# A change to a kernel

A Trainium2 kernel in raw Bass. Each change is traced through the code before it is run; then its result is given, and at the end why.

## The inputs

From the reference program:

~~~python
kernel_name = 'mk_xattn_ffn_d1_seqx_r4_72ed70'
~~~

The reference program's inputs, by name, type and shape:

~~~text
x: float32 [2, 1024, 256]
ctx_1024: float32 [2, 154, 256]
L0_xattn_Wq: float32 [256, 256]
L0_xattn_bq: float32 [256]
L0_xattn_Wkv: float32 [256, 512]
L0_xattn_bkv: float32 [512]
L0_xattn_Wo: float32 [256, 256]
L0_xattn_bo: float32 [256]
L0_ffn_Wg: float32 [256, 8]
L0_ffn_bg: float32 [8]
L0_ffn_W1: float32 [8, 256, 1024]
L0_ffn_b1: float32 [8, 1024]
L0_ffn_W2: float32 [8, 1024, 256]
L0_ffn_b2: float32 [8, 256]
~~~

## The kernel

This version passes the check below. Parts that the changes do not touch are left out, as marked.

~~~python
import math
from contextlib import ExitStack
import numpy as np
import concourse.bass as bass
from concourse import mybir
P = 128
B, NQ, NK, D = 2, 1024, 154, 256
H, DH = 16, 16
E, F = 8, 1024
NT = B * NQ // P
DC = D // P
FC = F // P
NP = H // 2
KW = 160
EXT = 2 * P
LIST = B * NQ + P
NBLK = (2 * B * NQ - E) // P + E
SPARE = NBLK - 2 * B * NQ // P
XROWS = E * LIST + SPARE * P
# ... lines 20 to 26 stand in the diff
EPS = 1e-5
KINK = NQ - NK
SX, SW = 2.0**8, 2.0**8
SCALE = 1 / math.sqrt(DH)
SQ, SK = 2.0**6 * SCALE, 2.0**8
S_SCORE = 2.0**14
S_ROW = 2.0**6
S_H = 2.0**6
SLOPES = [2.0 ** (-8.0 * (h + 1) / H) for h in range(H)]
R_BIAS, R_MAX, R_END = 48, 50, 64
C_ID = 0
C_IOTA = C_ID + P
C_BLK = C_IOTA + E
C_HALF = C_BLK + NBLK
C_MINUS = C_HALF + 1
# ... lines 42 to 48 stand in the diff
N_KEYS = 352
# ... lines 50 to 55 stand in the diff
def constants():
    c = np.zeros((P, C_END), np.float32)
    c[:, C_ID:C_ID + P] = np.eye(P)
    k = np.arange(NK)
    c[:, C_IOTA:C_IOTA + E] = np.arange(E)
    c[:, C_LE:C_LE + E * E] = np.tril(np.ones((E, E))).reshape(-1)
# ... lines 62 to 67 stand in the diff
    c[:, C_MASK + 2] = r < NK - 96
    c[:, C_MASK + 3] = (r >= 64) & (r < 64 + NK - 96)
    for hh in range(2):
        for p in range(NP):
            c[hh * NP + p, C_SLOPE:C_SLOPE + NK] = -SLOPES[2 * p + hh] * S_ROW * k
    h = np.zeros((P, H_END), np.float16)
    h[:, H_ID:H_ID + P] = np.eye(P)
# ... lines 75 to 81 stand in the diff
        low = np.minimum(k[None, :], u[:, None])
        kink[:, n * N_KEYS:n * N_KEYS + NK] = low
        kink[:, n * N_KEYS + 2 * P:n * N_KEYS + N_KEYS] = low[:, 0:96]
    for p in range(NP):
        even, odd = (2 * SLOPES[2 * p + n] * S_SCORE for n in range(2))
# ... lines 87 to 96 left out
    k_row = np.full((1, B * NP * NK), S_SCORE, np.float16)
    return {"c32": c, "c16": h, "kink": kink, "ids": ids, "q_rows": q_rows, "k_row": k_row}
def laid_out(a):
    def rows(w):
        return w.reshape(DC, P, -1).transpose(1, 0, 2).reshape(P, -1)
    def by_head(w):
        return w.reshape(-1, NP, 2, DH).transpose(0, 2, 3, 1).reshape(w.shape[0], D)
    def spread(v):
        return np.broadcast_to(v.reshape(1, -1), (P, v.size))
    wk, wv = a["L0_xattn_Wkv"][:, 0:D], a["L0_xattn_Wkv"][:, D:2 * D]
    bk, bv = a["L0_xattn_bkv"][0:D], a["L0_xattn_bkv"][D:2 * D]
# ... lines 108 to 114 stand in the diff
    for half in (0, 64):
        last[:, half:half + NK - 96] = ctx[:, 96:NK]
    pack_a = np.concatenate([rows(by_head(wk)), by_head(bk[None])[0].reshape(2, P).T, spread(by_head(bq[None])[0]), by_key(ext)], axis=1)
    pack_v = np.concatenate([rows(wv), spread(bv), by_key(last)], axis=1)
    pack_o = np.concatenate([rows(a["L0_xattn_Wo"]), rows(a["L0_ffn_Wg"]), spread(a["L0_ffn_bg"]),
                             a["L0_ffn_b1"].reshape(E * FC, P).T, spread(a["L0_xattn_bo"])], axis=1)
    heads = lambda v: v.reshape(NP, 2, DH).transpose(1, 0, 2).reshape(H, DH)
# ... lines 122 to 125 left out
def program(nc, x, w1, w2, bias2, pack_a, wq, pack_v, pack_o, b_qk, c32_in, c16_in, kink_in, ids_in, q_rows, k_row, out):
    f32, f16, i32, u32 = mybir.dt.float32, mybir.dt.float16, mybir.dt.int32, mybir.dt.uint32
# ... lines 128 to 132 left out
    kd = nc.dram_tensor("kd", [2, R_MAX, NP, B, NK], f16, kind="Internal").ap()
    qd = nc.dram_tensor("qd", [4, 2, R_END, NP, P], f16, kind="Internal").ap()
# ... lines 135 to 137 left out
    with ExitStack() as ctx:
        def sb(name, shape, dt):
            return ctx.enter_context(nc.sbuf_tensor(name, shape, dt))
        def sem(name):
            return ctx.enter_context(nc.semaphore(name))
        c32 = sb("c32", [P, C_END], f32)
        c16 = sb("c16", [P, H_END], f16)
# ... lines 145 to 147 left out
        late = sb("late", [P, O_END], f32)
# ... lines 149 to 151 left out
        cnt_f = sb("cnt_f", [P, 4, E], f32)
        cnt_i = sb("cnt_i", [P, 3, E], i32)
        ident = c32[:, C_ID:C_ID + P]
        ident16 = c16[:, H_ID:H_ID + P]
        tri16 = c16[:, H_TRI:H_TRI + P]
        one16 = c16[:, H_ONE:H_ONE + P]
        wos = late[:, O_W:O_W + 512].rearrange("p (c n) -> p c n", c=DC)
# ... lines 159 to 165 stand in the diff
            at[0] += n
            assert at[0] <= 11616
            return area[:, at[0] - n:at[0]]
        kk_w, kink_w, qs_w = words(2560), words(K_END // 2), words(2048)
        ptu_w, ptt_w, xr_w = words(2048), words(1024), words(2048)
        kk = kk_w.bitcast(f16).rearrange("p (b n k) -> p b n k", b=B, n=NP)
        kinks = kink_w.bitcast(f16)
        qs = qs_w.bitcast(f16).rearrange("p (s n t) -> p s n t", s=4, n=NP)
        ptu = ptu_w.rearrange("p (v k) -> p v k", v=4)
        ptt = ptt_w.rearrange("p (s k) -> p s k", s=2)
        xr = xr_w.rearrange("p (s d) -> p s d", s=8)
# ... lines 177 to 185 left out
        xn2 = sb("xn2", [P, D], f32)
# ... lines 187 to 190 left out
        mx = sb("mx", [P, H], f32)
        nb16 = sb("nb16", [P, 32], f16)
        nbT = sb("nbT", [P, 2, 32], f16)
        rec = sb("rec", [P, H], f32)
        lg = sb("lg", [P, E], f32)
        m8 = sb("m8", [P, E], f32)
        e8 = sb("e8", [P, E], f32)
        mi = sb("mi", [P, E], u32)
        oh = sb("oh", [P, 2, E], f32)
        ohr = sb("ohr", [P, 2, E], f32)
# ... lines 201 to 214 stand in the diff
        xn = region(E - 1, 0)[:, 512:768]
        xnT = region(E - 1, 0)[:, 768:1024]
        q16 = region(E - 1, 0)[:, 1024:1536].bitcast(f16).rearrange("p (s a n) -> p s a n", s=2, a=2)
        vv = region(E - 1, 1).rearrange("p (b h k d) -> p b h k d", b=B, h=H, k=2)
# ... lines 219 to 235 stand in the diff
        o_ps, q_ps, misc = ps[:, 5, :], ps[:, 6, :], ps[:, 7, :]
# ... lines 237 to 249 stand in the diff
        s = type("Sems", (), S)
        def wait(eng, semaphore, value):
            if not isinstance(value, int) or value > 0:
                eng.wait_ge(semaphore, value)
        def wait_alone(eng, semaphore, value):
# ... lines 255 to 283 left out
        def experts(eng, t, n):
            first = max(t, 0) if isinstance(t, int) else t
# ... lines 286 to 290 left out
        def blocks(step, eng, first, ahead=None, size=4):
# ... lines 292 to 309 left out
        def _(sp):
# ... lines 311 to 326 left out
            def write_q(t):
                k = t % 4
                parts = qd[k, :, 0:48].rearrange("h (a d) n t -> (d n) a h t", a=3)
                q_init_or_read(t)
                sp.wait_ge(s.q_hi, t + 1)
                for a in (0, 2):
                    sp.dma_start(parts[:, a], q16[:, t % 2, 0, :].rearrange("p (h t) -> p h t", h=2)).then_inc(S[f"qd_w{k}"], 16)
                sp.wait_ge(s.q_lo, t + 1)
                sp.dma_start(parts[:, 1], q16[:, t % 2, 1, :].rearrange("p (h t) -> p h t", h=2)).then_inc(S[f"qd_w{k}"], 16)
# ... lines 336 to 338 left out
            def read_q(t):
# ... lines 340 to 344 left out
                sp.dma_start(qs[:, k, :, :], qd[k].rearrange("h r n t -> (h r) n t")).then_inc(S[f"q_in{k}"], 16)
            def write_m(t):
                sp.wait_ge(s.nbT_d, t + 1)
                if t >= 2:
                    sp.wait_ge(S[f"m_in{(t - 2) % 4}"], 16 * ((t - 2) // 4 + 1))
                sp.dma_start(md[t % 2], nbT[:, t % 2, :]).then_inc(S[f"md_w{t % 2}"], 16)
            def read_m(t):
# ... lines 352 to 361 stand in the diff
                         q_rows.rearrange("(o r) k -> o (r k)", o=1).to_broadcast([8, 16 * NP * P])).then_inc(s.q_init, 16)
            sp.dma_start(v_sb, pack_v).then_inc(s.v_in, 16)
            load_x(2)
            sp.dma_start(c16[:], c16_in).then_inc(s.c16_in, 16)
            sp.dma_start(ids[:], ids_in).then_inc(s.c16_in, 16)
            sp.wait_ge(s.z_kk, 1)
            for hh in range(2):
# ... lines 369 to 387 stand in the diff
                if b == 0:
                    read_q(0)
            for u in range(2):
                load_w(u)
            load_x(3)
            sp.dma_start(late[:], pack_o).then_inc(s.o_in, 16)
            def turn(i):
                f1, f2, sc, mt, b1, b2 = stages(i)
# ... lines 396 to 434 left out
        def _(pool):
            pool.memset(vt[:, :, :, DH], 1.0).then_inc(s.z_vt, 1)
            pool.memset(vv.rearrange("p b h k d -> p (b h k d)"), 0.0).then_inc(s.z_vv, 1)
            pool.memset(nb16[:], 0.0).then_inc(s.z_nb, 1)
            pool.memset(pad_rows[:], 0.0).then_inc(s.z_pad, 1)
            pool.memset(cum[:], 0.0).then_inc(s.z_cum, 1)
            pool.wait_ge(s.c_in, 16)
            pool.wait_ge(s.z_cum, 1)
            def pad_ids():
# ... lines 444 to 463 stand in the diff
                pool.tensor_tensor(sel[:], oh[:, 0, :], oh[:, 1, :], ALU.add).then_inc(s.sel_d, 1)
                pool.wait_ge(s.sel_d, t + 1)
                wait(pool, s.cum_d, t)
                pool.tensor_tensor(cum[:, (t + 1) % 2, :], cum[:, t % 2, :], sel[:], ALU.add).then_inc(s.cum_d, 1)
            def weights_of(t, q):
# ... lines 469 to 486 left out
            def dispatch(t, q):
# ... lines 488 to 490 left out
                for c in range(2):
                    pool.indirect_dma_start(
                        out=xlist, out_offset=bass.IndirectOffsetOnAxis(ap=pos[:, q, c:c + 1], axis=0),
                        in_=rows[:, q, :].bitcast(i32), in_offset=None).then_inc(S[f"scat{q}"], 16)
            def turn(i):
                f1, f2, sc, mt, b1, b2 = stages(i)
                if b2 is not None and b2 > 0:
                    dispatch(b2 - 1, (b2 - 1) % 2)
                if b2 is not None:
# ... lines 500 to 510 stand in the diff
                turn(i)
            dispatch(NT - 1, (NT - 1) % 2)
            pool.wait_ge(s.x2_out, 16 * NT)
            def add_block(t, slot):
                wait_alone(pool, s.y_done, t + 1)
# ... lines 516 to 523 left out
        def _(act):
# ... lines 525 to 535 left out
            def exps(t, k):
                act.wait_ge(s.st_ps, NS * t + k + 1)
                wait(act, s.pv_d, 4 * (t - 1) + k)
                dst = ptt[:, t % 2, :] if k == 0 else ptu[:, k - 1, :]
                nc.scalar.activation(dst, ps[:, 3 + (NS * t + k) % 2, :], ACT.Exp, scale=1.0 / S_SCORE).then_inc(s.p_done, 1)
            def values():
                act.wait_ge(s.z_vv, 1)
                for n in range(3 * B):
# ... lines 544 to 548 left out
                    if r == 0:
                        nc.scalar.copy(to[:, :, 0, 0, 0:17], even).then_inc(s.v_done, 1)
                    elif r == 1:
                        nc.scalar.activation(to[:, :, 0, 1, 0:17], even, ACT.Copy, scale=m[0]).then_inc(s.v_done, 1)
                        nc.scalar.activation(to[:, :, 1, 0, 0:17], odd, ACT.Copy, scale=m[1]).then_inc(s.v_done, 1)
                    else:
                        for par in range(2):
                            nc.scalar.activation(to[:, par::2, 1, 1, 0:17], odd[:, par::2], ACT.Copy, scale=m[2 + par]).then_inc(s.v_done, 1)
# ... lines 557 to 576 stand in the diff
                    exps(mt, 1)
                if b1 is not None:
                    act.wait_ge(s.oT_ps, b1 + 1)
                    wait(act, s.pr_ps, b1)
                    nc.scalar.copy(oT[:], misc[:, 0:D]).then_inc(s.oT_d, 1)
                if mt is not None:
                    exps(mt, 2)
                if b2 is not None:
                    act.wait_ge(s.nm_d, b2 + 1)
                    wait(act, s.tail_d, 3 * b2)
                    nc.scalar.activation(e8[:], m8[:], ACT.Exp, bias=small[:, 0:1], accum_out=small[:, 1:2]).then_inc(s.e8_d, 1)
                if i == -3:
                    values()
                for u in units[0:1]:
                    split_w_hi(u)
# ... lines 592 to 600 stand in the diff
            def query(t):
                act.wait_ge(s.q_ps, t + 1)
# ... lines 603 to 614 stand in the diff
            nc.scalar.activation(warm[:], c32[:, C_HALF:C_HALF + 1], ACT.Gelu_apprx_tanh)
            act.wait_ge(s.sched_done, 2)
            act.wait_ge(s.o_in, 16)
            def copy_rows(t, par):
                act.wait_ge(s.xT_ps_d, t + 1)
                wait(act, s.h_ps_d, 2 * (t - 1))
                nc.scalar.copy(xT[par], xT_ps[par]).then_inc(s.xT_done, 1)
            def gelu_block(t, e, par):
                for m in range(2):
                    act.wait_ge(s.h_ps_d, 2 * t + m + 1)
                    wait(act, s.hh_lo, 2 * (t - 1))
                    for f in range(4):
                        c = 4 * m + f
                        last = nc.scalar.activation(h32[par][:, c * P:(c + 1) * P], h_ps[par][m][:, f * P:(f + 1) * P],
# ... lines 629 to 637 left out
        def _(dve):
            def norm1(t):
                dve.wait_ge(S[f"x_in{t % 8}"], 16 * (t // 8 + 1))
                dve.bn_stats(st1[:], xr[:, t % 8, :]).then_inc(s.st1_d, 1)
                dve.wait_ge(s.st1_d, t + 1)
                wait(dve, s.xn_d, t)
                dve.bn_aggr(mv1[:], st1[:]).then_inc(s.mv1_d, 1)
                dve.wait_ge(s.mv1_d, t + 1)
                dve.tensor_scalar(rs1[:, 0:1], mv1[:, 1:2], EPS, 1.0, ALU.add, ALU.mult).then_inc(s.ve1_d, 1)
            def query_lo(t):
                dve.wait_ge(s.q_hi, t + 1)
                dve.scalar_tensor_tensor(out=q16[:, t % 2, 1, :], in0=q_ps[:, D:2 * D], scalar=SQ, in1=q16[:, t % 2, 0, :],
# ... lines 650 to 656 stand in the diff
            dve.wait_ge(s.wkb_d, 1)
            dve.tensor_reduce(wkb.rearrange("p c (h n) -> p (c h) n", h=2), prod.rearrange("p (g d n) -> p g n d", g=4, d=DH),
                              AX.X, ALU.add).then_inc(s.wkb_d, 1)
            dve.wait_ge(s.bqk_in, 16)
            dve.tensor_tensor(fold[:, 0:DH], bk16[:, 0:DH], bk16[:, DH:2 * DH], ALU.mult).then_inc(s.fold_d, 1)
            dve.wait_ge(s.fold_d, 1)
            dve.tensor_reduce(fold[:, DH:DH + 1], fold[:, 0:DH], AX.X, ALU.add).then_inc(s.fold_d, 1)
            dve.wait_ge(s.fold_d, 2)
            dve.tensor_scalar(fold[:, DH + 1:DH + 2], fold[:, DH:DH + 1], S_ROW * SCALE, None, ALU.mult).then_inc(s.fold_d, 1)
            dve.wait_ge(s.fold_d, 3)
# ... lines 667 to 691 stand in the diff
                                         op0=ALU.mult, op1=ALU.subtract).then_inc(S[f"w_lo{u % NSTAGE}"], 1)
            def values():
                dve.wait_ge(s.v_in, 16)
                dve.wait_ge(s.z_vt, 1)
                for n in range(3 * B):
                    r, b = n // B, n % B
                    dve.wait_ge(s.v_ps, B * (r + 1))
# ... lines 699 to 701 left out
            def maxima(t, g):
                first, n = GROUPS[g]
                dve.wait_ge(s.s_ps, NG * t + g + 1)
                dve.tensor_reduce(mx[:, first:first + n], ps[:, (NG * t + g) % 3, 0:n * KW].rearrange("p (h k) -> p h k", h=n)[:, :, 0:NK],
                                  AX.X, ALU.max).then_inc(s.mx_d, 1)
            def turn(i):
                f1, f2, sc, mt, b1, b2 = stages(i)
# ... lines 709 to 719 stand in the diff
                    dve.reciprocal(rec[:], ov[:, :, DH]).then_inc(s.rec_d, 1)
                    dve.wait_ge(s.rec_d, b1 + 1)
                    wait(dve, s.oT_ps, b1)
                    dve.tensor_tensor(o32[:].rearrange("p (h d) -> p h d", h=H), ov[:, :, 0:DH],
                                      rec[:].unsqueeze(2).to_broadcast([P, H, DH]), ALU.mult).then_inc(s.o_norm, 1)
                if b2 is not None:
                    dve.wait_ge(s.lg_ps, b2 + 1)
# ... lines 727 to 732 left out
                    dve.tensor_scalar(small[:, 0:1], m8[:, 0:1], -1.0, None, ALU.mult).then_inc(s.nm_d, 1)
                    wait(dve, s.tail_d, 3 * b2)
                    dve.max_index(mi[:], m8[:], lg[:]).then_inc(s.mi_d, 1)
                    dve.wait_ge(s.mi_d, b2 + 1)
                    wait(dve, s.sel_d, b2)
                    wait(dve, s.ohr_d, b2)
                    dve.tensor_tensor(oh[:], c32[:, C_IOTA:C_IOTA + E].unsqueeze(1).to_broadcast([P, 2, E]),
# ... lines 740 to 746 stand in the diff
                if sc is not None:
                    maxima(sc, 4)
                for u in units[0:1]:
                    split_w_lo(u)
                if b1 is not None:
                    dve.wait_ge(s.pr_ps, b1 + 1)
# ... lines 753 to 755 left out
                if sc is not None:
                    maxima(sc, 5)
                if b1 is not None:
                    dve.wait_ge(s.st2_d, b1 + 1)
                    wait(dve, s.xn2_d, b1)
                    dve.bn_aggr(mv2[:], st2[:]).then_inc(s.mv2_d, 1)
                if sc is not None:
# ... lines 763 to 769 stand in the diff
                if sc is not None:
                    dve.wait_ge(s.nb_d, sc + 1)
                    wait(dve, S[f"md_w{sc % 2}"], 16 * (sc // 2))
                    dve.transpose(nbT[:, sc % 2, :], nb16[:]).then_inc(s.nbT_d, 1)
# ... lines 774 to 819 left out
            def split_h(t, m, par):
                cols = slice(m * 512, (m + 1) * 512)
# ... lines 822 to 860 left out
        def _(pe):
            def mm(out_, lhsT, rhs, start, stop, skip=False):
                return nc.tensor.matmul(out_, lhsT, rhs, start=start, stop=stop, skip_group_check=skip)
            THREE = ((0, 0), (0, 1), (1, 0))
            def turn_normed(t):
                pe.wait_ge(s.xn_d, t + 1)
                wait(pe, s.q_lo, t)
                for c in range(DC):
                    last = nc.tensor.transpose(q_ps[:, c * P:(c + 1) * P], xn[:, c * P:(c + 1) * P], ident)
                last.then_inc(s.xnT_ps, 1)
            def query(t):
                pe.wait_ge(s.xnT_d, t + 1)
                for hh in range(2):
                    for c in range(DC):
# ... lines 875 to 900 stand in the diff
                at_ = 2 * N_KEYS + (3 * p + n) * P
                return kinks[:, at_:at_ + P]
            def scores(t, g):
# ... lines 904 to 910 stand in the diff
                if g == 0:
                    pe.wait_ge(S[f"q_in{slot}"], 16 * (t // 4 + 1))
                wait(pe, s.mx_d, seq - 2)
# ... lines 914 to 927 stand in the diff
                seq = NS * t + k
                if k == 0:
                    pe.wait_ge(S[f"m_in{slot}"], 16 * (t // 4 + 1))
                wait(pe, s.p_done, seq - 1)
                keys = None if kink is None else kinks[:, kink * N_KEYS:(kink + 1) * N_KEYS]
                bank = ps[:, 3 + seq % 2, :]
                for n in range(NP if k == 0 else 4):
                    if k == 0:
                        p = n
                        dst = bank[64 * (p % 2):64 * (p % 2) + 64, p // 2 * P:(p // 2 + 1) * P]
                        w, extra = kk[:, b, p, 2 * P:2 * KW], ((2, 96),)
                    else:
                        p, c = 2 * (k - 1) + n // 2, n % 2
                        dst = bank[:, n * P:(n + 1) * P]
                        w, extra = kk[:, b, p, c * P:(c + 1) * P], (((0, 0), (1, 0)), ((0, P), (1, P), (2, 224)))[c]
                    last = mm(dst, w, qs[:, slot, p, :], True, kink is None, True)
                    if kink is not None:
                        width = 64 if k == 0 else P
                        for m, o in extra:
                            last = mm(dst, keys[:, o:o + width], diagonal(p, m), False, (m, o) == extra[-1], True)
                last.then_inc(s.st_ps, 1)
            def mix(t, g):
# ... lines 950 to 955 left out
                for k2 in range(2):
                    for j in range(4):
                        p, hh = 2 * g + j // 2, j % 2
                        if hh and k2:
                            moving = ptt[:, t % 2, p // 2 * P:(p // 2 + 1) * P]
                        else:
                            n = 2 * (p % 2) + (hh or k2)
                            moving = ptu[:, g, n * P:(n + 1) * P]
                        last = mm(o_ps[32 * j:32 * j + 32, g * P:(g + 1) * P], vv[:, b, 4 * g + j, k2, :], moving, k2 == 0, k2 == 1, True)
                last.then_inc(s.pv_d, 1)
            def turn(i):
# ... lines 967 to 976 stand in the diff
                    wait(pe, s.ohr_d, b2)
                    for c in range(DC):
                        last = nc.tensor.transpose(misc[:, c * P:(c + 1) * P], xn2[:, c * P:(c + 1) * P], ident)
                    last.then_inc(s.x2T_ps, 1)
                if b1 is not None:
                    pe.wait_ge(s.oe_d, b1 + 1)
                    for g in range(4):
                        last = nc.tensor.transpose(o_ps[:, g * P:(g + 1) * P], o_sb[:, g * P:(g + 1) * P], ident)
# ... lines 985 to 987 left out
                if b2 is not None:
                    pe.wait_ge(s.x2T_d, b2 + 1)
                    for c in range(DC):
                        last = mm(misc[:, 256:256 + E], x2T[:, c * P:(c + 1) * P], wgs[:, c, :], c == 0, c == 1)
# ... lines 992 to 994 left out
                if b1 is not None:
# ... lines 996 to 998 left out
                    for c in range(DC):
                        last = nc.tensor.transpose(misc[:, c * P:(c + 1) * P], o32[:, c * P:(c + 1) * P], ident)
# ... lines 1001 to 1010 left out
                if b1 is not None:
                    pe.wait_ge(s.oT_d, b1 + 1)
                    if b1 == 0:
                        pe.wait_ge(s.o_in, 16)
                        pe.wait_ge(s.bo_lo, 1)
# ... lines 1016 to 1024 stand in the diff
                    transposed(mt, 4)
                    mix(mt, 1)
                    mix(mt, 2)
                if b2 is not None:
                    pe.wait_ge(s.sel_d, b2 + 1)
                    wait(pe, s.cum_d, b2)
# ... lines 1031 to 1048 left out
            def turn_rows(t, slot):
                pe.wait_ge(S[f"xt_in{slot}"], per_block(t, slot) + 16)
                wait(pe, s.xT_done, t - 1)
                for n in range(4):
                    last = nc.tensor.transpose(xT_ps[slot % 2][:, n * P:(n + 1) * P], xt[slot][:, n * P:(n + 1) * P], ident16)
                last.then_inc(s.xT_ps_d, 1)
            def up(t, f, w1e, par):
# ... lines 1056 to 1059 left out
                for c in range(DC):
                    for a, z in THREE:
                        last = mm(h_ps[par][m][:, (f % 4) * P:(f % 4 + 1) * P], w1e[:, a, c * F + f * P:c * F + (f + 1) * P],
# ... lines 1063 to 1066 left out
            def down(t, c, w2e, par):
# ... lines 1068 to 1072 left out
                last = mm(y_ps[par][:, 0:D], hh_[par][:, 1, c * P:(c + 1) * P], w2e[:, 2 * c * D:(2 * c + 1) * D], False, c == FC - 1)
# ... lines 1074 to 1106 left out
~~~

## The check

Each version is built for the chip and then run in the instruction-level simulator with its race detector on. The run must end, and the outputs must be finite and agree with the reference within bounds. A version can fail by a data race, a semaphore race, a deadlock, NaN or inf, wrong values, a read of memory that it has not written, or a refusal by the build. The simulator fills memory that was never written with NaN and refuses most reads of bytes that still belong to an earlier tile.

## Change 1, to the kernel above

~~~diff
--- before.py
+++ after.py
@@ -20,7 +20,7 @@
 ROW = 2 * D + 8
 UNITS = E * 4
 FIRST, LAST = -4, NT + 2
-GROUPS = [(0, 3), (3, 3), (6, 3), (9, 3), (12, 2), (14, 2)]
+GROUPS = [(0, 3), (3, 3), (6, 2), (8, 3), (11, 3), (14, 2)]
 NG = len(GROUPS)
 NS = 5
 NSTAGE = 4
@@ -42,7 +42,8 @@
 C_MASK = C_MINUS + 1
 C_SLOPE = C_MASK + 4
 C_LE = C_SLOPE + NK
-C_END = C_LE + E * E
+C_ROW = C_LE + E * E
+C_END = C_ROW + 1
 H_ID, H_TRI, H_ONE = 0, P, 2 * P
 H_BASE, H_SMALL = 3 * P, 3 * P + E
 H_END = H_SMALL + P
@@ -50,6 +51,7 @@
 K_END = 2 * N_KEYS + NP * 3 * P
 A_WK, A_BK, A_BQ = 0, 512, 514
 A_CTX, A_END = 770, 770 + DC * B * EXT
+A_ONE = A_CTX + DC * EXT
 V_W, V_B, V_CTX, V_END = 0, 512, 768, 768 + DC * B * P
 O_W, O_WG, O_BG, O_B1, O_BO = 0, 512, 528, 536, 600
 O_END = O_BO + D
@@ -62,6 +64,7 @@
     c[:, C_BLK:C_BLK + NBLK] = np.arange(NBLK)
     c[:, C_HALF] = -0.5
     c[:, C_MINUS] = -1.0
+    c[1, C_ROW] = -1.0
     r = np.arange(P)
     c[:, C_MASK] = r < NK - P
     c[:, C_MASK + 1] = r >= KW - P
@@ -75,7 +78,7 @@
     h[:, H_TRI:H_TRI + P] = np.triu(np.ones((P, P)), 1)
     h[:, H_ONE:H_ONE + P] = 1.0
     h[0, H_BASE:H_BASE + E] = np.arange(E) * LIST
-    h[0, H_SMALL:H_SMALL + P] = 2.0**-7
+    h[0:2, H_SMALL:H_SMALL + P] = 2.0**-7
     kink = np.zeros((P, K_END), np.float16)
     for n in range(2):
         u = np.maximum((NQ // P - 2 + n) * P + np.arange(P) - KINK, 0)
@@ -108,7 +111,7 @@
     bq = a["L0_xattn_bq"]
     ctx = a["ctx_1024"]
     def by_key(keys):
-        return keys.reshape(B, -1, DC, P).transpose(3, 2, 0, 1).reshape(P, -1)
+        return keys.reshape(B, -1, DC, P).transpose(3, 0, 2, 1).reshape(P, -1)
     ext, last = np.zeros((B, EXT, D), np.float32), np.zeros((B, P, D), np.float32)
     ext[:, 0:NK] = ctx
     ext[:, KW:EXT] = ctx[:, 0:96]
@@ -159,7 +162,7 @@
         wgs = late[:, O_WG:O_WG + 16].rearrange("p (c n) -> p c n", c=DC)
         bg_bc = late[:, O_BG:O_BG + E]
         b1T = late[:, O_B1:O_B1 + E * FC]
-        bo_row = late[0:1, O_BO:O_BO + D]
+        bo_row = late[0:2, O_BO:O_BO + D]
         area = sb("area", [P, 11616], f32)
         at = [0]
         def words(n):
@@ -201,14 +204,14 @@
         pos = sb("pos", [P, 2, 2], i32)
         sel = sb("sel", [P, E], f16)
         cum = sb("cum", [P, 2, E], f16)
-        st1, mv1, rs1 = sb("st1", [P, 6], f32), sb("mv1", [P, 2], f32), sb("rs1", [P, 2], f32)
-        st2, mv2, rs2 = sb("st2", [P, 6], f32), sb("mv2", [P, 2], f32), sb("rs2", [P, 2], f32)
+        st1, mv1, rs1 = sb("st1", [P, 6], f32), sb("mv1", [P, 2], f32), sb("rs1", [P, 3], f32)
+        st2, mv2, rs2 = sb("st2", [P, 6], f32), sb("mv2", [P, 2], f32), sb("rs2", [P, 3], f32)
         ysb = [o32, xn2]
         wsel = sb("wsel", [P, 4, 2], f32)
         row_id = sb("row_id", [P, 4], i32)
         warm = sb("warm", [P, 1], f32)
         bk16, fold = sb("bk16", [H, 2 * DH], f32), sb("fold", [H, DH + 2], f32)
-        bo_hl = sb("bo_hl", [1, 2, D], f16)
+        bo_hl = sb("bo_hl", [2, D], f16)
         def region(e, half):
             return wts[:, e, 2 * half:2 * half + 2, :].rearrange("p a k -> p (a k)").bitcast(f32)
         wq_sb = region(E - 1, 0)[:, 0:512].rearrange("p (c n) -> p c n", c=DC)
@@ -219,17 +222,18 @@
         early = wts[:, E - 2, :, :].rearrange("p a k -> p (a k)").bitcast(f32)
         a_sb = early[:, 0:A_END]
         wk_sb = a_sb[:, A_WK:A_WK + 512].rearrange("p (c n) -> p c n", c=DC)
-        ctxT = a_sb[:, A_CTX:A_END].rearrange("p (c b k) -> p c b k", c=DC, b=B)
+        ctxT = a_sb[:, A_CTX:A_END].rearrange("p (b c k) -> p b c k", c=DC, b=B)
         v_sb = early[:, A_END:A_END + V_END]
         wv_sb = v_sb[:, V_W:V_W + 512].rearrange("p (c n) -> p c n", c=DC)
-        ctxL = v_sb[:, V_CTX:V_END].rearrange("p (c b k) -> p c b k", c=DC, b=B)
+        ctxL = v_sb[:, V_CTX:V_END].rearrange("p (b c k) -> p b c k", c=DC, b=B)
         prod = early[:, A_END + V_END:A_END + V_END + 512]
         wkb = early[:, A_END + V_END + 512:A_END + V_END + 544].rearrange("p (c n) -> p c n", c=DC)
         bk_s = early[:, A_END + V_END + 544:A_END + V_END + 546]
-        k32 = ptu_w[:, 0:616].rearrange("p (h k) -> p h k", h=2)
-        k16 = ptu_w[:, 616:1232].bitcast(f16).rearrange("p (a h k) -> p a h k", a=2, h=2)
-        kb32 = ptu_w[0:H, 1232:1540]
-        kb16 = ptu_w[0:H, 1540:1848].bitcast(f16).rearrange("p (a k) -> p a k", a=2)
+        bo16 = early[0:2, A_END + V_END + 546:A_END + V_END + 546 + D // 2].bitcast(f16)
+        k32 = ptu_w[:, 0:616].rearrange("p (b h k) -> p b h k", b=B, h=2)
+        k16 = ptu_w[:, 616:1232].bitcast(f16).rearrange("p (b a h k) -> p b a h k", b=B, a=2, h=2)
+        kb32 = ptu_w[0:H, 1232:1540].rearrange("p (b k) -> p b k", b=B)
+        kb16 = ptu_w[0:H, 1540:1848].bitcast(f16).rearrange("p (b a k) -> p b a k", b=B, a=2)
         slope = ptu_w[0:H, 1848:1848 + NK]
         vt = ptt_w[:, 0:3 * H * 17].rearrange("p (s h d) -> p s h d", s=3, h=H)
         ps = ctx.enter_context(nc.psum_tensor("ps", [P, 8, 512], f32))
@@ -237,13 +241,13 @@
         h_ps = [[ps[:, 2 * n + m, :] for m in range(2)] for n in range(2)]
         y_ps = [ps[:, 4, :], ps[:, 5, :]]
         xT_ps = [ps[:, 6, :].bitcast(f16)[:, 0:512], ps[:, 7, :].bitcast(f16)[:, 0:512]]
-        S = {n: sem(n) for n in """c_in c16_in a_in wq_in v_in o_in bqk_in kink_in q_init z_kk z_vv z_vt z_pad z_nb z_cum padid list_init
-            fold_d wkb_d bks_d k_ps kb_ps k32_d k_hi k_lo kb_d kb_hi kb_lo kd_w kk_in0 kk_in1 v_ps vt_d v_done
+        S = {n: sem(n) for n in """c_in c16_in a_in0 a_in1 wq_in v_in o_in bqk_in kink_in q_init z_kk z_vv z_vt z_pad z_nb z_cum padid list_init
+            fold_d wkb_d bks_d k_ps kb_ps k32_d k_hi k_lo kb_d kb_hi kb_lo kd_w0 kd_w1 kk_init kk_in0 kk_in1 v_ps vt_d v_done
             x_in0 x_in1 x_in2 x_in3 x_in4 x_in5 x_in6 x_in7 x2_out
-            w_stage0 w_stage1 w_stage2 w_stage3 w_hi w_lo0 w_lo1 w_lo2 w_lo3 bo_hi bo_lo
-            st1_d mv1_d ve1_d rstd1 xn_d xnT_ps xnT_d q_ps q_hi q_lo qd_w0 qd_w1 qd_w2 qd_w3 q_in0 q_in1 q_in2 q_in3
+            w_stage0 w_stage1 w_stage2 w_stage3 w_hi w_lo0 w_lo1 w_lo2 w_lo3 bo_up bo_hi bo_lo
+            st1_d mv1_d ve1_d rstd1 shift1 xn_d xnT_ps xnT_d q_ps q_hi q_lo qd_w0 qd_w1 qd_w2 qd_w3 q_in0 q_in1 q_in2 q_in3
             s_ps mx_d nb_d nbT_d md_w0 md_w1 m_in0 m_in1 m_in2 m_in3 st_ps p_done pv_d oe_d otr_ps rec_d o_norm oT_ps oT_d pr_ps x2_d
-            st2_d mv2_d ve2_d rstd2 xn2_d xs_hi xs_lo x2T_ps x2T_d lg_ps lg_d m8_d mi_d nm_d e8_d oh_d sel_d
+            st2_d mv2_d ve2_d rstd2 shift2 xn2_d xs_hi xs_lo x2T_ps x2T_d lg_ps lg_d m8_d mi_d nm_d e8_d oh_d sel_d
             cum_d rk_ps ohr_d pos_d gates tail_d scat0 scat1
             cnt_ps sched sched_done n_done pads b2_in
             xt_in0 xt_in1 xt_in2 xt_in3 xT_ps_d xT_done h_ps_d h_done hh_hi hh_lo y_ps_d yb_d wa_d wb_d ex_d y_done added apart""".split()}
@@ -352,10 +356,11 @@
                 sp.wait_ge(S[f"md_w{t % 2}"], 16 * (t // 2 + 1))
                 src = md[t % 2].rearrange("(j h n) t -> h n j t", j=4, h=4)[0:2]
                 sp.dma_start(qs[R_MAX:R_MAX + 65:64, t % 4, :, :].rearrange("p n (j t) -> p n j t", j=4), src).then_inc(S[f"m_in{t % 4}"], 16)
+            sp.dma_start(a_sb[:, 0:A_ONE], pack_a[:, 0:A_ONE]).then_inc(s.a_in0, 16)
             load_x(0)
-            sp.dma_start(a_sb, pack_a).then_inc(s.a_in, 16)
             sp.dma_start(c32[:], c32_in).then_inc(s.c_in, 16)
             sp.dma_start(region(E - 1, 0)[:, 0:512], wq).then_inc(s.wq_in, 16)
+            sp.dma_start(a_sb[:, A_ONE:A_END], pack_a[:, A_ONE:A_END]).then_inc(s.a_in1, 16)
             sp.dma_start(bk16[:], b_qk).then_inc(s.bqk_in, 16)
             load_x(1)
             sp.dma_start(qd[:, :, R_BIAS:R_END].rearrange("s h r n t -> (s h) (r n t)"),
@@ -369,19 +374,18 @@
                 cols = slice(hh * KW, hh * KW + NK)
                 row = 64 * hh + R_MAX
                 sp.dma_start(kk[row:row + 1, :, :, cols].rearrange("p b n k -> p (b n) k"),
-                             k_row.rearrange("o (n k) -> o n k", k=NK)).then_inc(s.kk_in0, 16)
-            sp.wait_ge(s.k_hi, 1)
-            parts = kd[:, 0:48].rearrange("h (a d) n b k -> (d n) a h (b k)", a=3)
-            for a in (0, 1):
-                sp.dma_start(parts[:, a], k16[:, 0]).then_inc(s.kd_w, 16)
-            sp.wait_ge(s.k_lo, 1)
-            sp.dma_start(parts[:, 2], k16[:, 1]).then_inc(s.kd_w, 16)
-            sp.wait_ge(s.kb_lo, 1)
-            for hh in range(2):
-                sp.dma_start(kd[hh, R_BIAS:R_MAX].rearrange("a n b k -> n a (b k)"), kb16[hh * NP:(hh + 1) * NP]).then_inc(s.kd_w, 16)
-            write_q(0)
-            sp.wait_ge(s.kd_w, 80)
+                             k_row.rearrange("o (n k) -> o n k", k=NK)).then_inc(s.kk_init, 16)
+            parts = kd[:, 0:48].rearrange("h (a d) n b k -> (d n) a h b k", a=3)
             for b in range(B):
+                sp.wait_ge(s.k_hi, b + 1)
+                for a in (0, 1):
+                    sp.dma_start(parts[:, a, :, b], k16[:, b, 0]).then_inc(S[f"kd_w{b}"], 16)
+                sp.wait_ge(s.k_lo, b + 1)
+                sp.dma_start(parts[:, 2, :, b], k16[:, b, 1]).then_inc(S[f"kd_w{b}"], 16)
+                if b == 0:
+                    write_q(0)
+            for b in range(B):
+                sp.wait_ge(S[f"kd_w{b}"], 80)
                 for hh in range(2):
                     cols = slice(hh * KW, hh * KW + NK)
                     sp.dma_start(kk[64 * hh:64 * hh + R_MAX, b, :, cols], kd[hh, :, :, b, :]).then_inc(S[f"kk_in{b}"], 16)
@@ -444,20 +448,11 @@
                 pool.wait_ge(s.c16_in, 32)
                 pool.wait_ge(s.z_pad, 1)
                 pool.tensor_copy(pad_rows[:, 2 * D:2 * D + 2].bitcast(i32), ids[:, NT:NT + 1]).then_inc(s.padid, 1)
-            def rstd(t, rs, done, ve_sem):
-                pool.wait_ge(ve_sem, t + 1)
+            def rstd(t, mv, rs, ready, done, shifted):
+                pool.wait_ge(ready, t + 1)
                 pool.tensor_tensor(rs[:, 1:2], rs[:, 0:1], c32[:, C_HALF:C_HALF + 1], ALU.pow).then_inc(done, 1)
-            def normed1(t):
-                rstd(t, rs1, s.rstd1, s.ve1_d)
-                pool.wait_ge(s.rstd1, t + 1)
-                wait(pool, s.xnT_ps, t)
-                pool.tensor_scalar(xn, xr[:, t % 8, :], mv1[:, 0:1], rs1[:, 1:2], ALU.subtract, ALU.mult).then_inc(s.xn_d, 1)
-            def normed2(t):
-                rstd(t, rs2, s.rstd2, s.ve2_d)
-                pool.wait_ge(s.rstd2, t + 1)
-                wait(pool, s.x2T_ps, t)
-                wait(pool, s.xs_hi, t)
-                pool.tensor_scalar(xn2[:], xr[:, t % 8, :], mv2[:, 0:1], rs2[:, 1:2], ALU.subtract, ALU.mult).then_inc(s.xn2_d, 1)
+                pool.wait_ge(done, t + 1)
+                pool.tensor_scalar(rs[:, 2:3], mv[:, 0:1], rs[:, 1:2], -1.0, ALU.mult, ALU.mult).then_inc(shifted, 1)
             def chosen(t):
                 pool.wait_ge(s.oh_d, t + 1)
                 wait(pool, s.rk_ps, t)
@@ -500,11 +495,11 @@
                     rows_lo(b2, b2 % 2)
                     chosen(b2)
                 if f1 is not None:
-                    normed1(f1)
+                    rstd(f1, mv1, rs1, s.ve1_d, s.rstd1, s.shift1)
                 if b2 is not None:
                     weights_of(b2, b2 % 2)
                 if b1 is not None:
-                    normed2(b1)
+                    rstd(b1, mv2, rs2, s.ve2_d, s.rstd2, s.shift2)
                 if i == -2:
                     pad_ids()
             for i in range(FIRST, LAST):
@@ -557,20 +552,23 @@
             def turn(i):
                 f1, f2, sc, mt, b1, b2 = stages(i)
                 units = weight_units(i)
+                if b2 is not None:
+                    normed2(b2)
                 if f2 is not None and f2 > 0:
-                    normed(f2)
+                    turned(f2)
                 if b1 is not None:
                     act.wait_ge(s.pv_d, 4 * b1 + 4)
                     wait(act, s.otr_ps, b1)
                     nc.scalar.copy(o_sb[:], o_ps).then_inc(s.oe_d, 1)
                 if f2 is not None and f2 > 0:
                     query(f2)
+                if i < -1 and f1 is not None and f1 > 0:
+                    normed1(f1)
                 if b2 is not None:
                     act.wait_ge(s.x2T_ps, b2 + 1)
                     wait(act, s.lg_ps, b2)
                     nc.scalar.copy(x2T[:], misc[:, 0:D]).then_inc(s.x2T_d, 1)
                     wait(act, S[f"scat{b2 % 2}"], 32 * (b2 // 2))
-                    act.wait_ge(s.xn2_d, b2 + 1)
                     nc.scalar.copy(rows[:, b2 % 2, 0:D], xn2[:]).then_inc(s.xs_hi, 1)
                 if mt is not None:
                     exps(mt, 0)
@@ -592,9 +590,21 @@
                 if mt is not None:
                     exps(mt, 3)
                     exps(mt, 4)
+                if i >= -1 and f1 is not None:
+                    normed1(f1)
                 for u in units[1:2]:
                     split_w_hi(u)
-            def normed(t):
+            def normed1(t):
+                act.wait_ge(s.shift1, t + 1)
+                wait(act, s.xnT_ps, t)
+                nc.scalar.activation(xn, xr[:, t % 8, :], ACT.Identity, bias=rs1[:, 2:3], scale=rs1[:, 1:2]).then_inc(s.xn_d, 1)
+            def normed2(t):
+                act.wait_ge(s.shift2, t + 1)
+                wait(act, s.x2T_ps, t)
+                wait(act, s.xs_lo, t)
+                nc.scalar.activation(xn2[:], xr[:, t % 8, :], ACT.Identity, bias=rs2[:, 2:3], scale=rs2[:, 1:2]).then_inc(s.xn2_d, 1)
+                act.wait_ge(s.xn2_d, t + 1)
+            def turned(t):
                 act.wait_ge(s.xnT_ps, t + 1)
                 wait(act, s.q_ps, t)
                 nc.scalar.copy(xnT, q_ps[:, 0:D]).then_inc(s.xnT_d, 1)
@@ -603,12 +613,18 @@
                 if t >= 2:
                     act.wait_ge(S[f"qd_w{(t - 2) % 4}"], 48 * ((t - 2) // 4 + 1))
                 nc.scalar.activation(q16[:, t % 2, 0, :], q_ps[:, D:2 * D], ACT.Copy, scale=SQ).then_inc(s.q_hi, 1)
-            normed(0)
-            act.wait_ge(s.k32_d, 2)
-            nc.scalar.copy(k16[:, 0], k32).then_inc(s.k_hi, 1)
-            act.wait_ge(s.kb_d, 2)
-            nc.scalar.copy(kb16[:, 0], kb32).then_inc(s.kb_hi, 1)
-            query(0)
+            normed1(0)
+            turned(0)
+            for b in range(B):
+                act.wait_ge(s.k32_d, 2 * (b + 1))
+                nc.scalar.copy(k16[:, b, 0], k32[:, b]).then_inc(s.k_hi, 1)
+                act.wait_ge(s.kb_d, b + 1)
+                nc.scalar.copy(kb16[:, b, 0], kb32[:, b]).then_inc(s.kb_hi, 1)
+                if b == 0:
+                    query(0)
+                act.wait_ge(s.kb_lo, b + 1)
+                for hh in range(2):
+                    act.dma_start(kd[hh, R_BIAS:R_MAX, :, b].rearrange("a n k -> n a k"), kb16[hh * NP:(hh + 1) * NP, b]).then_inc(S[f"kd_w{b}"], 16)
             for i in range(FIRST, LAST):
                 turn(i)
             pad_lists(act, range(E // 2, E))
@@ -650,7 +666,7 @@
                                          op0=ALU.mult, op1=ALU.subtract).then_inc(s.q_lo, 1)
             dve.memset(kk_w.bitcast(u32), 0).then_inc(s.z_kk, 1)
             norm1(0)
-            dve.wait_ge(s.a_in, 16)
+            dve.wait_ge(s.a_in0, 16)
             dve.tensor_scalar(bk_s, a_sb[:, A_BK:A_BK + 2], SK, None, ALU.mult).then_inc(s.bks_d, 1)
             dve.tensor_tensor(prod.rearrange("p (c n) -> p c n", c=DC), wk_sb,
                               a_sb[:, A_BQ:A_BQ + D].unsqueeze(1).to_broadcast([P, DC, D]), ALU.mult).then_inc(s.wkb_d, 1)
@@ -667,25 +683,29 @@
             dve.wait_ge(s.c_in, 16)
             dve.tensor_scalar(slope, c32[0:H, C_SLOPE:C_SLOPE + NK], fold[:, DH + 1:DH + 2], None, ALU.add).then_inc(s.fold_d, 1)
             dve.wait_ge(s.bks_d, 1)
-            for hh in range(2):
-                dve.wait_ge(s.k_ps, hh + 1)
-                dve.tensor_scalar(k32[:, hh], ps[:, hh, 0:B * NK], SK, bk_s[:, hh:hh + 1], ALU.mult, ALU.add).then_inc(s.k32_d, 1)
-            dve.wait_ge(s.fold_d, 4)
-            dve.wait_ge(s.kb_ps, 1)
-            dve.scalar_tensor_tensor(out=kb32.rearrange("p (b k) -> p b k", b=B), in0=ps[0:H, 2, 0:B * NK].rearrange("p (b k) -> p b k", b=B),
-                                     scalar=S_ROW * SCALE, in1=slope.unsqueeze(1).to_broadcast([H, B, NK]),
-                                     op0=ALU.mult, op1=ALU.add).then_inc(s.kb_d, 2)
-            dve.wait_ge(s.k_hi, 1)
-            dve.tensor_tensor(k16[:, 1], k32, k16[:, 0], ALU.subtract).then_inc(s.k_lo, 1)
-            dve.wait_ge(s.kb_hi, 1)
-            dve.tensor_tensor(kb16[:, 1], kb32, kb16[:, 0], ALU.subtract).then_inc(s.kb_lo, 1)
-            query_lo(0)
+            for b in range(B):
+                cols = slice(b * NK, (b + 1) * NK)
+                for hh in range(2):
+                    dve.wait_ge(s.k_ps, 2 * b + hh + 1)
+                    dve.tensor_scalar(k32[:, b, hh], ps[:, hh, cols], SK, bk_s[:, hh:hh + 1], ALU.mult, ALU.add).then_inc(s.k32_d, 1)
+                dve.wait_ge(s.fold_d, 4)
+                dve.wait_ge(s.kb_ps, b + 1)
+                dve.scalar_tensor_tensor(out=kb32[:, b], in0=ps[0:H, 2, cols], scalar=S_ROW * SCALE, in1=slope,
+                                         op0=ALU.mult, op1=ALU.add).then_inc(s.kb_d, 1)
+                dve.wait_ge(s.k_hi, b + 1)
+                dve.tensor_tensor(k16[:, b, 1], k32[:, b], k16[:, b, 0], ALU.subtract).then_inc(s.k_lo, 1)
+                dve.wait_ge(s.kb_hi, b + 1)
+                dve.tensor_tensor(kb16[:, b, 1], kb32[:, b], kb16[:, b, 0], ALU.subtract).then_inc(s.kb_lo, 1)
+                if b == 0:
+                    query_lo(0)
             def bo_split():
                 dve.wait_ge(s.o_in, 16)
-                dve.tensor_scalar(bo_hl[:, 0, :], bo_row, 2.0**7, None, ALU.mult).then_inc(s.bo_hi, 1)
+                dve.tensor_scalar(bo_row, bo_row, 2.0**7, None, ALU.mult).then_inc(s.bo_up, 1)
+                dve.wait_ge(s.bo_up, 1)
+                dve.tensor_copy(bo16, bo_row).then_inc(s.bo_hi, 1)
                 dve.wait_ge(s.bo_hi, 1)
-                dve.scalar_tensor_tensor(out=bo_hl[:, 1, :], in0=bo_row, scalar=2.0**7, in1=bo_hl[:, 0, :],
-                                         op0=ALU.mult, op1=ALU.subtract).then_inc(s.bo_lo, 1)
+                dve.scalar_tensor_tensor(out=bo_hl[:], in0=bo16, scalar=c32[0:2, C_ROW:C_ROW + 1], in1=bo_row,
+                                         op0=ALU.mult, op1=ALU.add).then_inc(s.bo_lo, 1)
             def split_w_lo(u):
                 dve.wait_ge(s.w_hi, u + 1)
                 dve.scalar_tensor_tensor(out=unit_place(u, 1), in0=staged(u), scalar=SW, in1=unit_place(u, 0),
@@ -709,11 +729,16 @@
                 units, earlier = weight_units(i), weight_units(i - 1)
                 if b2 is not None and b2 > 0:
                     positions(b2 - 1)
-                if sc is not None:
+                if i < 0 and f1 is not None and f1 > 0:
+                    norm1(f1)
+                if sc is not None and i >= 0:
                     for g in range(3):
                         maxima(sc, g)
                 if f2 is not None and f2 > 0:
                     query_lo(f2)
+                if sc is not None and i < 0:
+                    for g in range(3):
+                        maxima(sc, g)
                 if b1 is not None:
                     dve.wait_ge(s.otr_ps, b1 + 1)
                     ov = o_ps.rearrange("p (h d) -> p h d", h=H)
@@ -740,7 +765,7 @@
                                       mi[:, 0:2].unsqueeze(2).to_broadcast([P, 2, E]), ALU.is_equal).then_inc(s.oh_d, 1)
                 if sc is not None:
                     maxima(sc, 3)
-                if f1 is not None and f1 > 0:
+                if i >= 0 and f1 is not None:
                     norm1(f1)
                 for u in earlier[1:2]:
                     split_w_lo(u)
@@ -763,7 +788,8 @@
                     if sc == 0:
                         dve.wait_ge(s.z_nb, 1)
                     dve.wait_ge(s.mx_d, NG * (sc + 1))
-                    dve.tensor_scalar(nb16[:, 0:H], mx[:], -1.0 / S_SCORE, None, ALU.mult).then_inc(s.nb_d, 1)
+                    dve.tensor_scalar(nb16[:, 0:H].rearrange("q (h n) -> q h n", h=2), mx[:].rearrange("q (n h) -> q h n", h=2), -1.0 / S_SCORE, None,
+                                      ALU.mult).then_inc(s.nb_d, 1)
                 if b1 is not None:
                     dve.wait_ge(s.mv2_d, b1 + 1)
                     dve.tensor_scalar(rs2[:, 0:1], mv2[:, 1:2], EPS, 1.0 / (SX * SX), ALU.add, ALU.mult).then_inc(s.ve2_d, 1)
@@ -875,26 +901,30 @@
                         last = mm(q_ps[:, D + hh * P:D + (hh + 1) * P], wq_sb[:, c, hh * P:(hh + 1) * P], xnT[:, c * P:(c + 1) * P],
                                   c == 0, c == 1)
                 last.then_inc(s.q_ps, 1)
-            pe.wait_ge(s.a_in, 16)
-            for hh in range(2):
+            def keys_of(b):
+                pe.wait_ge(S[f"a_in{b}"], 16)
+                cols = slice(b * NK, (b + 1) * NK)
+                for hh in range(2):
+                    for c in range(DC):
+                        last = mm(ps[:, hh, cols], wk_sb[:, c, hh * P:(hh + 1) * P], ctxT[:, b, c, 0:NK], c == 0, c == 1)
+                    last.then_inc(s.k_ps, 1)
+                if b == 0:
+                    pe.wait_ge(s.wkb_d, 2)
                 for c in range(DC):
-                    last = mm(ps[:, hh, 0:B * NK].rearrange("p (b k) -> p b k", b=B), wk_sb[:, c, hh * P:(hh + 1) * P],
-                              ctxT[:, c, :, 0:NK], c == 0, c == 1)
-                last.then_inc(s.k_ps, 1)
-            pe.wait_ge(s.wkb_d, 2)
-            for c in range(DC):
-                last = mm(ps[0:H, 2, 0:B * NK].rearrange("p (b k) -> p b k", b=B), wkb[:, c, :], ctxT[:, c, :, 0:NK], c == 0, c == 1)
-            last.then_inc(s.kb_ps, 1)
+                    last = mm(ps[0:H, 2, cols], wkb[:, c, :], ctxT[:, b, c, 0:NK], c == 0, c == 1)
+                last.then_inc(s.kb_ps, 1)
+            keys_of(0)
             pe.wait_ge(s.c_in, 16)
             turn_normed(0)
             pe.wait_ge(s.wq_in, 16)
             query(0)
+            keys_of(1)
             def values():
                 pe.wait_ge(s.v_in, 16)
                 for r in range(3):
                     for b in range(B):
                         for c in range(DC):
-                            keys = ctxL[:, c, b, :] if r == 2 else ctxT[:, c, b, r * P:(r + 1) * P]
+                            keys = ctxL[:, b, c, :] if r == 2 else ctxT[:, b, c, r * P:(r + 1) * P]
                             last = mm(ps[:, 3 + r, b * D:(b + 1) * D], keys, wv_sb[:, c, :], c == 0, c == 1)
                         last.then_inc(s.v_ps, 1)
             def diagonal(p, n):
@@ -904,7 +934,8 @@
                 b, slot, kink = t % B, t % 4, kink_of(t)
                 seq = NG * t + g
                 if t == 0 and g == 0:
-                    pe.wait_ge(s.kk_in0, 64)
+                    pe.wait_ge(s.kk_init, 32)
+                    pe.wait_ge(s.kk_in0, 32)
                     pe.wait_ge(s.kb_d, 2)
                 if t == 1 and g == 0:
                     pe.wait_ge(s.kk_in1, 32)
@@ -914,14 +945,21 @@
                 if kink is not None:
                     pe.wait_ge(s.kink_in, 16)
                 first, n = GROUPS[g]
-                for j in range(n):
-                    hh, p = (first + j) // NP, (first + j) % NP
-                    dst = ps[:, seq % 3, j * KW:j * KW + NK]
-                    last = mm(dst, qs[:, slot, p, :], kk[:, b, p, hh * KW:hh * KW + NK], True, kink is None, True)
+                end, bank = first + n, ps[:, seq % 3, :]
+                at_ = first
+                while at_ < end:
+                    p, hh = at_ // 2, at_ % 2
+                    both = hh == 0 and at_ + 1 < end
+                    width = KW + NK if both else NK
+                    dst = bank[:, (at_ - first) * KW:(at_ - first) * KW + width]
+                    last = mm(dst, qs[:, slot, p, :], kk[:, b, p, hh * KW:hh * KW + width], True, kink is None, True)
                     if kink is not None:
                         keys = kinks[:, kink * N_KEYS:kink * N_KEYS + NK]
-                        for m in ((0, 1), (2,))[hh]:
-                            last = mm(dst, diagonal(p, m), keys, False, m > 0, True)
+                        for h in range(at_, at_ + 1 + both):
+                            dst = bank[:, (h - first) * KW:(h - first) * KW + NK]
+                            for m in ((0, 1), (2,))[h % 2]:
+                                last = mm(dst, diagonal(p, m), keys, False, m > 0, True)
+                    at_ += 1 + both
                 last.then_inc(s.s_ps, 1)
             def transposed(t, k):
                 b, slot, kink = t % B, t % 4, kink_of(t)
@@ -967,10 +1005,12 @@
                 f1, f2, sc, mt, b1, b2 = stages(i)
                 if f2 is not None and f2 > 0:
                     turn_normed(f2)
+                    if i < 0:
+                        query(f2)
                 if sc is not None:
                     for g in range(3):
                         scores(sc, g)
-                if f2 is not None and f2 > 0:
+                if f2 is not None and f2 > 0 and i >= 0:
                     query(f2)
                 if b2 is not None:
                     pe.wait_ge(s.xn2_d, b2 + 1)
@@ -1016,9 +1056,7 @@
                         pe.wait_ge(s.c16_in, 32)
                     for c in range(DC):
                         mm(misc[:, D:2 * D], oT[:, c * P:(c + 1) * P], wos[:, c, :], c == 0, False)
-                    for z in range(2):
-                        last = mm(misc[:, D:2 * D], c16[0:1, H_SMALL:H_SMALL + P], bo_hl[:, z, :], False, z == 1)
-                    last.then_inc(s.pr_ps, 1)
+                    mm(misc[:, D:2 * D], c16[0:2, H_SMALL:H_SMALL + P], bo_hl[:], False, True).then_inc(s.pr_ps, 1)
                 if sc is not None:
                     scores(sc, 5)
                 if mt is not None:
~~~

### Trace

Step 1. The hunks in order.
- GROUPS is recut (3,3,2,3,3,2).
- C_ROW, A_ONE and `c[1, C_ROW]` are added, and H_SMALL now covers two rows.
- `by_key` becomes batch-major.
- `bo_row` and `bo_hl` become two rows, and rs1/rs2 become three columns.
- ctxT, ctxL, k32, k16, kb32 and kb16 become batch-major; bo16 is new.
- Semaphores a_in0/1, kd_w0/1, kk_init, bo_up, shift1 and shift2 are new.
- SP splits the pack_a load and the kd writes by batch.
- Pool's normed1/normed2 become `rstd` plus a shift.
- ACT takes over normed1 and normed2, and runs the key prologue per batch with its own DMAs.
- DVE runs the key prologue per batch, changes `bo_split`, moves norm1 and the early maxima, and permutes nb16.
- PE gets `keys_of(b)` on banks 0 to 2, paired score matmuls, an early query and a K=2 bias matmul.

Step 2. Layout. `transpose(3, 0, 2, 1)` gives (P, B, DC, K), which matches `"p (b c k)"`. A_ONE = 770 + 512 = 1282 ends exactly after batch 0. Wk, bk and bq lie below 770, so DVE's `a_in0` wait covers them. PE's `values()` reads both batches after `keys_of(1)` has waited for a_in1. k16 holds 2·2·2·154 = 1232 halves in 616 words; kb16 holds 616 halves in 308 words. Both fit.

Step 3. Scores. Group (0,3): at_=0 is a pair, width 314 at offset 0; at_=2 is single, width 154 at offset 320, ending at 474. Group (3,3): at_=3 has hh=1, offset 0, kk columns 160:314; then pair 4,5 at offset 160, ending at 474. Group (14,2) is one pair. All fit 512 columns. Could the columns between heads, 154 to 159, be unwritten? `dve.memset(kk_w.bitcast(u32), 0)` covers them, and the maxima read only `0:NK`. Each kink chain ends before the next start=True in its bank, so clearing the bits loses no partial sum. mx is now in (n h) order, and `mx[:].rearrange("q (n h) -> q h n", h=2)` restores the (h n) order that nb16 had. Values hold.

Step 4. kd counts. Per batch SP issues three DMAs and ACT two, so 5·16 = 80, matching `sp.wait_ge(S[f"kd_w{b}"], 80)`; no partial value is awaited. kk_init gets 32 and kk_in0 gets 32, as PE waits. kd row 48:50 writes follow `kb_lo`. SP's `write_q(0)` sits between the batches: it needs q_hi and q_lo for tile 0, both produced before ACT's and DVE's batch 1. PE's query(0) precedes `keys_of(1)`. No cycle here.

Step 5. Norm handoff. Pool waits `ready`, writes rs[:,1:2], waits `done`, then writes rs[:,2:3] = -mean·rstd. ACT waits shift, and x·rstd + shift equals the old formula. Can DVE overwrite mv1 or rs1 early? norm1(t) has `wait(dve, s.xn_d, t)` before bn_aggr, and ACT increments xn_d after reading rs1. The xn2_d wait does likewise for mv2. ACT's overwrite of xn2 waits for x2T_ps and xs_lo. The xr slot's reload condition is in lines left out.

Step 6. Turn order. For i<0, PE runs turn_normed, query, scores; ACT runs turned, query, normed1; DVE runs norm1, query_lo, maxima. query_lo needs q_hi, which needs PE's query, now issued ahead of the scores. At i=-1 normed1 moves to the end of ACT's turn, and DVE's next norm1 waits for it in turn 0. normed2(b2) at the head of ACT's turn needs shift2 from the previous Pool turn, which needs the previous DVE turn's ve2. This shows no deadlock, though `stages` is not printed.

Step 7. Bias. Row 0 is 0·bo16 + 128·bo, rounded; row 1 is 128·bo − bo16. With two rows of 2^-7 the sum is hi + lo. `spread` fills both bo rows. bo16 ends at word 1794 + 1280 + 546 + 128 = 3748; one expert's four 2048-half units make 4096 words. bo_up and bo_hi order the three DVE instructions. C_ROW is read after c_in, waited for earlier on DVE.

Step 8. Banks in the key prologue. PE's `keys_of(0)` writes `ps[:, hh, 0:154]` for hh 0 and 1, and `ps[0:H, 2, 0:154]`. DVE then reads them: `dve.tensor_scalar(k32[:, b, hh], ps[:, hh, cols], ...)` after k_ps 1 and 2, and the kb32 instruction after kb_ps 1. PE later runs `keys_of(1)`, writing columns 154:308 of the same banks 0, 1 and 2. What makes PE wait for DVE's batch-0 reads?

Step 9. PE's waits between the two calls are c_in 16; xn_d 1 (q_lo at 0 waits for nothing); wq_in 16; xnT_d 1; then `pe.wait_ge(S[f"a_in{b}"], 16)` for a_in1. xn_d 1 comes from ACT's normed1(0), behind shift1, behind DVE's ve1 in norm1(0), which DVE issues before any k32 read. xnT_d 1 comes from `turned(0)`, before ACT's `k32_d` wait. The rest are DMA counts. None follows k32_d 1, k32_d 2 or kb_d 1. The first PE wait tied to those reads is `pe.wait_ge(s.kb_d, 2)` in scores, after `keys_of(1)`.

Step 10. Is it harmless because the columns differ? The PSUM page of the Trainium skill says that TensorE writing and VectorE reading one bank and quadrant at once is a collision, even at disjoint columns, and asks for guarding by bank. The old code wrote both batches of a bank in one accumulation before k_ps, so DVE read a finished bank. The `v_ps` code keeps such a guard, `dve.wait_ge(s.v_ps, B * (r + 1))`, waiting for both batches in a bank. The new loop has none.

Step 11. Could timing separate them? DVE's k32 for batch 0 also follows c_in and the fold chain, while PE goes through query(0) and two more DMAs. They probably fall apart in time, but no semaphore fixes that. Batch 1's reads come after their own k_ps, and the later score writes wait for kb_d 2.

Step 12. Weighing. Arithmetic, counts and queue order close on the printed lines. The unordered pair is PE's batch-1 writes and DVE's batch-0 reads of banks 0 to 2. The forecast is a PSUM bank conflict in the prologue, reported as a data race. The doubt is whether the detector goes by bank or by bytes, since the columns do not overlap.

Verdict before the run: it fails with a data race (chance of passing: 36 in 100).

### Result

The version failed with a data race.

~~~text
PsumBankConflict: PSUM bank conflict (core 0): PE WRITE(ps) and the earlier DVE READ(ps) both use PSUM bank 0, partitions 0-31, and nothing orders them: the earlier instruction is DVE instruction #12 and engine PE is only synchronized with DVE instructions through #7.
Prior Instruction I-2974 : DVE TensorScalarPtr wait:S[k_ps]>=1 out=[dt.float32@area_set+6496:[[11616, 128], [1, 154]]] in=[dt.float32@ps_set:[[4096, 128], [1, 154]], 256, dt.float32@wts_set+28194:[[32768, 128], [1, 1]]] op0=AluOpType.mult reverse0=False op1=AluOpType.add reverse1=False apply_transpose=False is_tensor_scalar_addr=False is_scalar_tensor_tensor=False is_tensor_tensor_scan=False negate_second_output=False  update:S[k32_d]++1
Current Instruction I-4511 :  PE Matmult wait:S[a_in1]>=16 out=[dt.float32@ps_set+154:[[4096, 128], [1, 154]]] in=[dt.float32@wts_set+25858:[[32768, 128], [1, 154]], dt.float32@wts_set+24576:[[32768, 128], [1, 128]]] start_tensor_calc=True stop_tensor_calc=False tile_size=(128, 128) tile_position=(0, 0) 
~~~

## Trying a fix

Steps 8 to 10 found this fault: the DVE read of bank 0 behind `k_ps` 1 is instruction #12, PE is synchronized with DVE only through #7, and PE's conflicting write is the batch-1 matmul behind `a_in1`. `keys_of(1)` needs a wait on `kb_d` 1.

~~~diff
--- before.py
+++ after.py
@@ -904,4 +904,5 @@
             def keys_of(b):
                 pe.wait_ge(S[f"a_in{b}"], 16)
+                wait(pe, s.kb_d, b)
                 cols = slice(b * NK, (b + 1) * NK)
                 for hh in range(2):
~~~

`kb_d` 1 comes from DVE's last batch-0 read, after both k32 reads in DVE order, so it covers banks 0, 1 and 2. Batch 0 skips the wait. DVE reaches that increment from `keys_of(0)`, the fold chain and DMA counts, none behind `keys_of(1)`, so no cycle arises. The risk is a hidden second fault in the moved norms, the bo16 overlay or left-out buffer guards. Chance of passing: 74 in 100.

The patched version passed the check.

The run confirms the one wait: PE's batch-1 writes to banks 0 to 2 now follow DVE's batch-0 reads, and the check passes; the patched version was not run on a chip. It cures the fault. It also holds the batch-1 writes to banks 0 and 1 until the bank 2 read, which those two banks do not need. The split by batch stays. The overlay and buffer risks in the forecast were guesses at left-out lines; no fault showed.

## Why change 1 failed

The rule that decides the case is to order PSUM accesses of different engines by bank and quadrant, not by address; it comes from the PSUM page of the Trainium skill. Before the change each of the three banks was written for both batches before `k_ps` or, for bank 2, `kb_ps` let DVE read.

A chip would be harmed if the two overlap in time: the PSUM page reports a collision error and wrong read data. Whether they overlap was not run.

The trace in hindsight. Steps 8 to 10 decided it. The result settles step 12's doubt: the detector goes by bank, naming bank 0 though DVE's read starts at column 0 and covers 154 columns, and PE's write starts at column 154. Step 9 has one slip that leaves the verdict alone: `kb_d` 2 is not the first PE wait tied to those reads. `pe.wait_ge(s.kk_in0, 32)` stands before it in `scores` and, through kd_w0, follows DVE's `k_lo` 1 and `kb_lo` 1; it too comes after `keys_of(1)`. The recount agrees: A_ONE 1282, bo16 ending at 3748, and 5·16 = 80 for each kd_w. Step 6 rested on the unprinted `stages`, and step 5 left the xr reload open; the patched version passes with both unchanged. Step 11's timing remark was a guess and no run shows it. The message does not name banks 1 and 2; by the code their batch-0 reads were unordered in the same way, and the wait on `kb_d` 1 covers them too.

To carry over. When one PSUM fill that is read once is split into parts read separately, check that every later TensorE write to the same bank and quadrant is ordered after the other engines' reads of the earlier parts, even at disjoint columns.
